# A change to a kernel

A Trainium2 kernel in raw Bass. Each change is traced through the code before it is run; then its result is given, and at the end why.

## The inputs

The reference program's inputs, by name, type and shape:

~~~text
x: float32 [384, 1024]
src: int32 [12672]
dst: int32 [12672]
edge_type_5: int32 [12672]
L0_gnn_edge_type_weights: float32 [4]
L0_gnn_wq: float32 [1024, 1024]
L0_gnn_bq: float32 [1024]
L0_gnn_wk: float32 [1024, 1024]
L0_gnn_bk: float32 [1024]
L0_gnn_wv: float32 [1024, 1024]
L0_gnn_bv: float32 [1024]
L0_gnn_wiq: float32 [1024, 1024]
L0_gnn_biq: float32 [1024]
L0_gnn_wik: float32 [1024, 1024]
L0_gnn_bik: float32 [1024]
L0_gnn_wiv: float32 [1024, 1024]
L0_gnn_biv: float32 [1024]
L0_gnn_wo: float32 [1024, 1024]
L0_gnn_bo: float32 [1024]
L0_ffn_W1: float32 [4096, 1024]
L0_ffn_b1: float32 [4096]
L0_ffn_W2: float32 [1024, 4096]
L0_ffn_b2: float32 [1024]
~~~

## The kernel

This version passes the check below. Parts that the changes do not touch are left out, as marked.

~~~python
import itertools
from contextlib import ExitStack
import concourse.bass as bass
from concourse import mybir
F32 = mybir.dt.float32
F32R = mybir.dt.float32r
BF16 = mybir.dt.bfloat16
F16 = mybir.dt.float16
I32 = mybir.dt.int32
ALU = mybir.AluOpType
ACT = mybir.ActivationFunctionType
AX = mybir.AxisListType
P = 128
N = 384
NT = N // P
D = 1024
KO = D // P
HD = 64
PAIRS = D // (2 * HD)
F = 4 * D
FT = F // P
E = 12672
CH = E // P
CPI = 8
BLOCKS = -(-CH // CPI)
TABLES = 5
CPT = -(-CH // TABLES)
CELL_BLOCKS = (0, 4, *range(CPI, CH, CPI))
COLUMNS = [t * CPT + c for c in range(CPT) for t in range(TABLES) if t * CPT + c < CH]
LOSER = float(1 << 18)
COMPARED = (range(0, 3), range(3, 6), range(6, 8))
STAGE1, STAGE2, STAGE3 = 3 * KO, 4 * KO, 4 * KO + 2 * PAIRS
HALVES = 2 * FT
G_STAGE1, G_VALUES, G_PAIRS = (1, 3, 4, 4, 4, 4, 4, 3), (2, 1, 2, 1, 2, 1, 2, 1), (4, 2, 3, 3, 3, 3, 4, 3)
ETYPES = 4
EPS = 1e-5
UNSET = -3.0e38
NEAREST = 2.0 ** -126
BO_AT = (3, 4, 5)
WO_FIRST = 3
WO_BY_POOL = (3, 4, 6, 7)
WO_IN_SLOT = (1, 2, 0)
H_SCALE = 1024.0
H_SUM_MAX = 1024.0
BANK_PROJ, BANK_SCORE, BANK_TURN, BANK_PV = 0, 3, 5, (2, 7)
BANK_GSUM = 7
BANK_VALUES = (3, 4, 5, 6, 7, 2)
BANK_HID, BANK_Y = 0, 2
VALUE_PARTS = [(n, c) for n in range(NT) for c in range(2)]
H_BANKS = ((2, 7), (0, 1), (2, 7))
O_BANKS = (0, 1, 3, 4, 5, 6)
LAG = 1
TURNS = PAIRS + LAG + 1
Y_PARTS = [(n, c) for n in range(NT) for c in range(2)]
Y_BY_POOL = ((0, 1), (1, 1))
Y_ORDER = (0, 2, 1, 4, 3, 5)
def wait(eng, sem, value):
    if not (isinstance(value, int) and value <= 0):
        eng.wait_ge(sem, value)
def gnn_ffn_kernel(nc, x, edge_rows, edge_cols, edge_w, w_slabs, biases, bo, ffn_slabs, b1, b2, out):
# ... lines 61 to 63 left out
    with ctx:
        def sb(name, shape, dt, scope=ctx):
            return scope.enter_context(nc.sbuf_tensor(name, shape, dt))
        def sem(name):
            return ctx.enter_context(nc.semaphore(name))
        xs = sb("xs", [P, NT, D], F32)
        raw = sb("raw", [P, 3, D], F32)
        w_hi = sb("w_hi", [P, 3, D], F32R)
        w_lo = sb("w_lo", [P, 3, D], F32R)
        hT_hi = sb("hT_hi", [P, KO, N], F32R)
        hT_lo = sb("hT_lo", [P, KO, N], F32R)
        stream = sb("stream", [P, 4, D], F32)
# ... lines 76 to 79 left out
        ones = sb("ones", [P, P], F32)
# ... lines 81 to 85 left out
        gsum = sb("gsum", [P, 2], F32)
        thr = sb("thr", [P, 2], F32)
# ... lines 88 to 126 left out
        wo_hi = sb("wo_hi", [P, KO - 3, D], F32R, late)
        wo_lo = sb("wo_lo", [P, KO - 3, D], F32R, late)
        b2r = sb("b2r", [P, D], F32, late)
        sgn = sb("sgn", [P, 2, 2, D], F16, late)
        tern = sb("tern", [P, 2, 2, D], F16, late)
# ... lines 132 to 137 left out
        bank = [ctx.enter_context(nc.psum_tensor(f"bank{i}", [P, 512], F32)) for i in range(8)]
# ... lines 139 to 141 left out
        key_dram = nc.dram_tensor("key_scratch", [CH * P], F32, kind="Internal").ap()
        tables = [nc.dram_tensor(f"mask_table{t}", [N * N, 1], F32, kind="Internal").ap() for t in range(TABLES)]
# ... lines 144 to 156 left out
        pool_hi, pool_lo = sem("pool_hi"), sem("pool_lo")
        v2_hi_made, v2_lo_made = sem("v2_hi_made"), sem("v2_lo_made")
        wo_lo_made = [sem(f"wo_lo_made{k}") for k in range(3, KO)]
# ... lines 160 to 175 left out
        pv_done, pv_hi, pv_lo = sem("pv_done"), sem("pv_hi"), sem("pv_lo")
        pv_moved, pv_summed = sem("pv_moved"), sem("pv_summed")
        gsum_made, gsum_all = sem("gsum_made"), sem("gsum_all")
# ... lines 179 to 183 left out
        sgn_made, tern_made = sem("sgn_made"), sem("tern_made")
        hid_done, relu_done = sem("hid_done"), sem("relu_done")
        act_hi_made, act_lo_made = sem("act_hi_made"), sem("act_lo_made")
        y_step, y_done, y_scaled, out_done = sem("y_step"), sem("y_done"), sem("y_scaled"), sem("out_done")
# ... lines 188 to 192 left out
        def w2_ready(eng, i, j):
            if i < 2:
                eng.wait_ge(w_lo_made, STAGE2 + 2 * i + j + 1)
            else:
                eng.wait_ge(pool_lo, 2 * i + j - 2 - (i == 2))
        @block.sync
        def _(sp):
# ... lines 200 to 202 left out
            sp.dma_start(rows_i[:], edge_rows).then_inc(rows_in, 16)
            sp.dma_start(raw[:, 0], w_slabs[0]).then_inc(raw_in[0], 16)
            sp.dma_start(cols_i[:], edge_cols).then_inc(edges_in, 16)
            sp.dma_start(bias[:], biases).then_inc(const_in, 16)
            sp.dma_start(raw[:, 1], w_slabs[1]).then_inc(raw_in[1], 16)
            sp.wait_ge(key_made, 1)
            sp.dma_start(key_dram.rearrange("(c p) -> c p", p=P), key_rows[:]).then_inc(key_out, 16)
            def set_table(t):
                sp.dma_start(tables[t].rearrange("(n p m) o -> p n (m o)", n=NT, p=P),
                             (zeros if t else first_table)[:]).then_inc(tables_set[t], 16)
            def fetch_keys(b):
                n = min(CPI, CH - b * CPI)
                wait(sp, keys_used, b - 1)
                sp.dma_start(key_bc[b % 2][:, 0:n * P],
                             key_dram[b * CPI * P:(b * CPI + n) * P].partition_broadcast(P)).then_inc(key_in[b % 2], 16)
            sp.wait_ge(first_made, NT + 1)
            set_table(0)
            sp.wait_ge(key_out, 16)
            fetch_keys(0)
            sp.dma_start(raw[:, 2], w_slabs[2]).then_inc(raw_in[2], 16)
            for t in range(1, 4):
                set_table(t)
            def fetch_gamma(g):
                if g < 3:
                    sp.wait_ge(ln_turned, KO)
                elif g == 3:
                    sp.wait_ge(bo_added, NT)
                else:
                    sp.wait_ge(gamma_done, g - 3)
                sp.dma_start(stream[:, g % 4], ffn_slabs[g]).then_inc(gamma_in[g % 4], 16)
            gammas = itertools.count()
            def fetch_slab(s):
                sp.wait_ge(w_lo_made, s - 2)
                sp.dma_start(raw[:, s % 3], w_slabs[s]).then_inc(raw_in[s % 3], 16)
            for i in range(KO):
                for j in range(3):
# ... lines 239 to 255 left out
            def fetch_pair(i, j):
                if i < 2:
                    sp.wait_ge(w_lo_made, STAGE2 - 2 + 2 * i + j + (i == 1))
                else:
                    w2_ready(sp, i - 1, j)
                slot = (2, 0)[j]
                sp.dma_start(raw[:, slot], w_slabs[STAGE2 + 2 * i + j]).then_inc(raw_in[slot], 16)
            for j in range(2):
                fetch_pair(0, j)
            for _ in range(G_VALUES[KO - 1]):
                fetch_gamma(next(gammas))
            sp.wait_ge(w_lo_made, STAGE2)
            sp.dma_start(raw[:, 1], w_slabs[STAGE3 + 2]).then_inc(raw_in[1], 16)
            for i in range(1, PAIRS + 1):
                for j in range(2):
# ... lines 271 to 282 left out
            for k in range(3, KO):
                slot = WO_IN_SLOT[k % 3]
                if k < 6:
                    sp.wait_ge(pool_lo, (WO_FIRST, 2 * PAIRS - 2, 2 * PAIRS - 1)[k - 3])
                else:
                    sp.wait_ge(wo_lo_made[k - 6], 1)
                sp.dma_start(raw[:, slot], w_slabs[STAGE3 + k]).then_inc(raw_in[slot], 16)
            sp.wait_ge(slab_done, STAGE3)
            sp.dma_start(b2r[:], b2.partition_broadcast(P)).then_inc(b2_in, 16)
            def fetch_ffn(t, u):
                for m in range(2):
                    if isinstance(t, int) and t < 2:
                        sp.wait_ge(gamma_done, HALVES)
                    else:
                        sp.wait_ge(tern_made, t * 2 + m - 3)
                    sp.dma_start(stream[:, 2 * m + u], ffn_slabs[t + m * FT]).then_inc(ffn_in[m][u], 16)
            for u in range(2):
                fetch_ffn(u, u)
# ... lines 301 to 310 left out
        def _(pool):
            g = nc.gpsimd
            g.memset(ones[:], 1.0).then_inc(consts, 1)
            pool.wait_ge(consts, 1)
            g.affine_select(out=ident[:], in_=ones[:], compare_op=ALU.is_equal, fill=0.0, base=0,
# ... lines 316 to 319 left out
            def step(ins):
                pcount[0] += 1
                ins.then_inc(p_pre, 1)
                pool.wait_ge(p_pre, pcount[0])
# ... lines 324 to 330 left out
            step(g.tensor_tensor(ew_n[:, 1], ew_n[:, 0], ew_s[:, 2], ALU.add))
            g.tensor_scalar(ew_n[:, 2], ew_n[:, 1], 8.0, NEAREST, ALU.mult, ALU.max).then_inc(ew_made, 1)
            pool.wait_ge(ew_made, 1)
            step(g.tensor_scalar(on_diag[:], ident[:], ew_n[:, 2, ETYPES - 1:ETYPES], None, ALU.mult))
# ... lines 335 to 338 left out
            pool.wait_ge(w_hi_made, 1)
            g.tensor_tensor(w_lo[:, 0], raw[:, 0], w_hi[:, 0].bitcast(F32), ALU.subtract).then_inc(w_lo_made, 1)
            pool.wait_ge(edges_in, 16)
            step(g.tensor_scalar(value[:], cols_i[:, 2], 0.0, ew_n[:, 2, ETYPES - 1:ETYPES], ALU.is_equal, ALU.mult))
# ... lines 343 to 345 left out
            for c in range(CH):
                t, n = c % TABLES, c // TABLES
                if c in CELL_BLOCKS:
                    pool.wait_ge(cells_made, CELL_BLOCKS.index(c) + 1)
                if n:
                    pool.wait_ge(scattered[t], 16 * n)
                else:
                    pool.wait_ge(tables_set[t], 16)
                g.indirect_dma_start(out=tables[t], out_offset=bass.IndirectOffsetOnAxis(ap=cell[:, c:c + 1], axis=0),
                                     in_=value[:, c:c + 1], in_offset=None, bounds_check=N * N - 1,
                                     oob_is_err=False).then_inc(scattered[t], 16)
            halved = itertools.count(1)
            def split_slot(slot, loads, done):
                pool.wait_ge(raw_in[slot], 16 * loads)
                pool.wait_ge(slab_done, done)
                g.tensor_copy(w_hi[:, slot], raw[:, slot]).then_inc(pool_hi, 1)
                pool.wait_ge(pool_hi, next(halved))
                g.tensor_tensor(w_lo[:, slot], raw[:, slot], w_hi[:, slot].bitcast(F32),
                                ALU.subtract).then_inc(pool_lo, 1)
            def pv_low(f):
                pool.wait_ge(pv_hi, f + 1)
                g.tensor_tensor(hT_lo[:, f], pv_whole[:], hT_hi[:, f].bitcast(F32), ALU.subtract).then_inc(pv_lo, 1)
            for i in range(1, PAIRS):
                split_slot(2, KO + 4 + i, STAGE2 + 2 * i + 1)
                if i > LAG:
                    pv_low(i - LAG - 1)
                split_slot(0, KO + 5 + i, STAGE2 + 2 * i + 2)
                if i == 1:
                    split_slot(1, KO + 4, STAGE2)
            for k in WO_BY_POOL:
                pool.wait_ge(w_hi_made, STAGE2 + 4 + k - 2)
                g.tensor_tensor(wo_lo[:, k - 3], raw[:, WO_IN_SLOT[k % 3]], wo_hi[:, k - 3].bitcast(F32),
                                ALU.subtract).then_inc(wo_lo_made[k - 3], 1)
            pool.wait_ge(b2_in, 16)
            for n in range(NT):
                pool.wait_ge(h2_made[n], 2)
                pool.wait_ge(relu_done, 4 * n + 4)
                g.tensor_tensor(xs[:, n], xs[:, n], b2r[:], ALU.add).then_inc(b2_added, 1)
            pool.wait_ge(b2_added, NT)
            for i, (n, c) in enumerate(Y_BY_POOL):
                at = slice(c * 512, (c + 1) * 512)
                pool.wait_ge(y_scaled, i + 1)
                g.tensor_tensor(xs[:, n, at], xs[:, n, at], raw[:, n, at],
                                ALU.add).then_inc(y_ready[Y_PARTS.index((n, c))], 1)
        @block.scalar
        def _(eng):
            a = nc.scalar
            count = [0]
            def step(ins):
                count[0] += 1
                ins.then_inc(a_pre, 1)
                eng.wait_ge(a_pre, count[0])
# ... lines 398 to 401 left out
            def first_moments():
                eng.wait_ge(x_in[0], 16)
                a.activation(stream[:, 3], xs[:, 0], ACT.Copy, accum_out=sums[:, 0:1]).then_inc(moments, 1)
                eng.wait_ge(moments, 1)
                a.activation(mv[:, 0, 0:1], sums[:, 0:1], ACT.Copy, scale=1.0 / D).then_inc(moments_made, 1)
                a.activation(sums[:, 1:2], sums[:, 0:1], ACT.Copy, scale=-1.0 / D).then_inc(moments, 1)
                eng.wait_ge(moments, 2)
                a.activation(stream[:, 3], xs[:, 0], ACT.Square, bias=sums[:, 1:2],
                             accum_out=sums[:, 2:3]).then_inc(moments, 1)
                eng.wait_ge(moments, 3)
                a.activation(mv[:, 0, 1:2], sums[:, 2:3], ACT.Copy, scale=1.0 / D).then_inc(moments_made, 1)
            first_moments()
            step(a.activation(ew_s[:, 4], ew_s[:, 0], ACT.Sqrt))
            def root(k, tiles):
                eng.wait_ge(var_made, k + 1)
                a.activation(ln_s[:, 1, tiles], ln_s[:, 0, tiles], ACT.Sqrt, scale=0.25).then_inc(sd_made, 1)
            root(0, slice(0, NT))
            def split(s):
                eng.wait_ge(raw_in[s % 3], (s // 3 + 1) * 16)
                wait(eng, slab_done, s - 2)
                a.activation(w_hi[:, s % 3], raw[:, s % 3], ACT.Copy).then_inc(w_hi_made, 1)
            split(0)
            a.activation(ew_s[:, 3], ew_s[:, 0], ACT.Exp, scale=-1.0)
# ... lines 425 to 430 left out
            def magnitudes():
                g = next(gammas)
                eng.wait_ge(gamma_in[g % 4], (g // 4 + 1) * 16)
                a.activation(stream[:, g % 4], stream[:, g % 4], ACT.Abs,
                             accum_out=gacc[:, g:g + 1]).then_inc(gamma_done, 1)
# ... lines 436 to 449 left out
            for b, (n, c) in zip(BANK_VALUES, VALUE_PARTS):
                a.activation(v2[:, n, 4 * c:4 * c + 4, 0:4:3],
                             bank[b][:].rearrange("p (a b c) -> p a b c", a=4, b=2), ACT.Copy).then_inc(v2_hi_made, 1)
            def signs(t, u, m):
                eng.wait_ge(ffn_in[m][u], (t // 2 + 1) * 16 if isinstance(t, int) else t * 8 + 16 - 8 * u)
                wait(eng, tern_made, t * 2 + m - 3)
                a.activation(sgn[:, m, u], stream[:, 2 * m + u], ACT.Sign, bias=thr[:, m:m + 1]).then_inc(sgn_made, 1)
            def split_out(k):
                slot = WO_IN_SLOT[k % 3]
                eng.wait_ge(raw_in[slot], 16 * ((KO + 5, KO + 12, KO + 13)[k % 3] + k // 6))
                eng.wait_ge(slab_done, STAGE3)
                a.activation(wo_hi[:, k - 3], raw[:, slot], ACT.Copy).then_inc(w_hi_made, 1)
            def split_pair(j):
                slot = (2, 0)[j]
                eng.wait_ge(raw_in[slot], 16 * (KO + 4 + j))
                eng.wait_ge(slab_done, STAGE2 + 1 + j)
                a.activation(w_hi[:, slot], raw[:, slot], ACT.Copy).then_inc(w_hi_made, 1)
            def exp(p, k):
                if 0 <= p < PAIRS:
                    eng.wait_ge(score_max, p * 6 + k + 1)
                    a.activation(probs[:, k], probs[:, k], ACT.Exp, bias=sm[:, 0, k:k + 1], scale=-1.0,
                                 accum_out=sm[:, 2, k:k + 1]).then_inc(exped, 1)
            def turn(p, k):
                if 0 <= p < PAIRS:
                    n, h = k // 2, k % 2
                    eng.wait_ge(turned_done, p * 6 + k + 1)
                    a.activation(pT_hi[h][:, :, n * P:(n + 1) * P],
                                 bank[BANK_TURN + (k + 1) % 2][:, 0:N].rearrange("p (a b) -> p a b", a=NT),
                                 ACT.Copy).then_inc(turn_hi, 1)
            def pv_move(p, h):
                if 0 <= p < PAIRS:
                    rows, others = slice(HD * h, HD * h + HD), slice(HD * (1 - h), HD * (1 - h) + HD)
                    eng.wait_ge(pv_done, p * 2 + h + 1)
                    a.activation(pv_tail[rows], bank[BANK_PV[h]][others, 0:N], ACT.Copy).then_inc(pv_moved, 1)
            def pv_out(p):
                if 0 <= p < PAIRS:
                    eng.wait_ge(pv_summed, p * 2 + 2)
                    a.activation(hT_hi[:, p], pv_whole[:], ACT.Copy).then_inc(pv_hi, 1)
            def project_out(i, j):
                if i < PAIRS:
                    eng.wait_ge(slab_done, STAGE2 + 2 * i + j + 1)
                    wait(eng, scored, (i - 2 + j) * 6 + 6)
                    a.activation(qk_hi[i % 2][j][:], bank[BANK_PROJ + j][:, 0:N], ACT.Identity,
                                 bias=bias[:, 3 + j, i:i + 1]).then_inc(proj_hi_made, 1)
            def stage2(i):
                p, f = i - LAG, i - LAG - 1
                def gamma(k):
                    if i < PAIRS and k < G_PAIRS[i]:
                        magnitudes()
                turn(f, 2)
                turn(f, 3)
                gamma(3)
                if i == PAIRS:
                    split_out(3)
                if i == TURNS - 1:
                    split_out(6)
                exp(p, 0)
                exp(p, 1)
                turn(f, 4)
                turn(f, 5)
                if i == PAIRS:
                    split_out(4)
                if i == TURNS - 1:
                    split_out(7)
                    eng.wait_ge(gsum_all, 2)
                    signs(0, 0, 0)
                gamma(2)
                exp(p, 2)
                exp(p, 3)
                if i == PAIRS:
                    split_out(5)
                project_out(i, 0)
                if i == 0:
                    split_pair(0)
                pv_move(f, 0)
                pv_move(f, 1)
                turn(p, 0)
                turn(p, 1)
                gamma(0)
                pv_out(f)
                exp(p, 4)
                exp(p, 5)
                gamma(1)
                project_out(i, 1)
                if i == 0:
                    split_pair(1)
            for i in range(TURNS):
                stage2(i)
            def ln_high(n):
                for half in range(2):
                    eng.wait_ge(ln_turned, KO + 2 * n + half + 1)
                    a.activation(h2_hi[:, half * 4:half * 4 + 4, n * P:(n + 1) * P],
                                 bank[H_BANKS[n][half]][:].rearrange("p (a b) -> p a b", a=4), ACT.Copy,
                                 scale=H_SCALE).then_inc(ln_hi, 1)
            signs(0, 0, 1)
            signs(1, 1, 0)
            root(1, slice(0, 2))
            ln_high(0)
            ln_high(1)
            root(2, slice(2, 3))
            ln_high(2)
            signs(1, 1, 1)
            def relu(t, u):
                eng.wait_ge(hid_done, t + 1)
                wait(eng, act_lo_made, t - 1)
                a.activation(act[:, u], bank[BANK_HID + u][:, 0:N], ACT.Relu, bias=b1s[:, bass.ds(t, 1)],
                             scale=hs[:, 4:5]).then_inc(relu_done, 1)
                eng.wait_ge(relu_done, t + 1)
                wait(eng, y_step, t - 1)
                a.activation(act_hi[:, u], act[:, u], ACT.Copy).then_inc(act_hi_made, 1)
            relu(0, 0)
# ... lines 561 to 572 left out
        def _(dve):
            v = nc.vector
            count = [0]
            def step(ins):
                count[0] += 1
                ins.then_inc(pre, 1)
                dve.wait_ge(pre, count[0])
            def row_keys():
                dve.wait_ge(rows_in, 16)
                v.scalar_tensor_tensor(out=key_rows[:], in0=rows_i[:, 0], scalar=float(N), in1=rows_i[:, 1],
                                       op0=ALU.mult, op1=ALU.add).then_inc(key_made, 1)
            def edge_keys():
                dve.wait_ge(edges_in, 16)
                step(v.scalar_tensor_tensor(out=key_col[:], in0=cols_i[:, 0], scalar=float(N), in1=cols_i[:, 1],
                                            op0=ALU.mult, op1=ALU.add))
            def scales(k, tiles):
                v.tensor_scalar(ln_s[:, 0, tiles], mv[:, tiles, 1], EPS, None, ALU.add).then_inc(var_made, 1)
                dve.wait_ge(sd_made, k + 1)
                step(v.reciprocal(ln_s[:, 2, tiles], ln_s[:, 1, tiles]))
                step(v.tensor_tensor(ln_s[:, 3, tiles], ln_s[:, 2, tiles], ln_s[:, 0, tiles], ALU.mult))
                step(v.scalar_tensor_tensor(out=ln_s[:, 4, tiles], in0=ln_s[:, 3, tiles], scalar=0.25,
                                            in1=ln_s[:, 1, tiles], op0=ALU.mult, op1=ALU.add))
                v.reciprocal(ln_s[:, 5, tiles], ln_s[:, 4, tiles]).then_inc(scale_made, 1)
                dve.wait_ge(scale_made, k + 1)
            def normalized(h, n, half, made):
                at = slice(half * D // 2, (half + 1) * D // 2)
                v.tensor_scalar(h[:, n, at], xs[:, n, at], mv[:, n, 0:1], ln_s[:, 5, n:n + 1], ALU.subtract,
                                ALU.mult).then_inc(made, 1)
            for n in range(1, NT):
                if n == NT - 1:
# ... lines 603 to 614 left out
            def split(s):
                dve.wait_ge(w_hi_made, s + 1)
                v.tensor_tensor(w_lo[:, s % 3], raw[:, s % 3], w_hi[:, s % 3].bitcast(F32),
                                ALU.subtract).then_inc(w_lo_made, 1)
            def compare(b, chunks):
                first, n, keys = b * CPI, min(CPI, CH - b * CPI), key_bc[b % 2]
# ... lines 621 to 623 left out
                if chunks[0] == 0:
                    dve.wait_ge(key_in[b % 2], b // 2 * 16 + 16)
                    wait(dve, cells_made, b + (b > 0))
                for c in chunks:
                    ins = v.scalar_tensor_tensor(out=keys[:, c * P:(c + 1) * P], in0=keys[:, c * P:(c + 1) * P],
                                                 scalar=key_col[:, first + c:first + c + 1], in1=later[:],
                                                 op0=ALU.is_equal, op1=ALU.mult, accum_out=later_n[:, c:c + 1])
                if chunks[-1] == n - 1 or (b == 0 and chunks[-1] == 3):
                    done = chunks[-1] + 1
                    since = 4 if b == 0 and done > 4 else 0
                    ins.then_inc(*((keys_used, 1) if done == n else (first_cells, 1)))
                    if done == n:
                        dve.wait_ge(keys_used, b + 1)
# ... lines 637 to 639 left out
                    v.scalar_tensor_tensor(out=cell[:, at], in0=later_n[:, since:done], scalar=LOSER, in1=key_col[:, at],
                                           op0=ALU.mult, op1=ALU.add).then_inc(cells_made, 1)
            for ko in range(KO):
                dve.wait_ge(ln_hi, ko + 1)
                v.tensor_tensor(hT_lo[:, ko], bank[ko][:, 0:N], hT_hi[:, ko].bitcast(F32),
                                ALU.subtract).then_inc(ln_lo, 1)
            def low_of(out_ap, made, j, b):
                dve.wait_ge(proj_hi_made, made)
                return v.scalar_tensor_tensor(out=out_ap[0], in0=bank[BANK_PROJ + j][:, 0:N], scalar=b,
                                              in1=out_ap[1].bitcast(F32), op0=ALU.add, op1=ALU.subtract)
            def low_q(s):
                i, j = s // 3, s % 3
                low_of((qkv_lo[j][:, i], qkv_hi[j][:, i]), s + 1, j, bias[:, j, i:i + 1]).then_inc(proj_lo_made, 1)
# ... lines 653 to 657 left out
            for s in range(1, STAGE1):
# ... lines 659 to 663 left out
                if s == 2:
                    dve.wait_ge(const_in, 32)
                    step(v.tensor_reduce(hs[:, 0:1], b1c[:], AX.X, ALU.max, apply_absolute_value=True))
                    dve.wait_ge(first_made, NT + 1)
                    v.tensor_scalar(on_diag[:], ones[:], hs[:, 0:1], None, ALU.mult).then_inc(b1_max, 1)
                if s in BO_AT:
                    dve.wait_ge(bo_in, 16)
# ... lines 671 to 674 left out
            def hidden_scale():
                dve.wait_ge(b1_all, 1)
                step(v.tensor_reduce(hs[:, 1:2], bank[BANK_PROJ][:, 0:P], AX.X, ALU.max))
                step(v.tensor_scalar(hs[:, 2:3], hs[:, 1:2], H_SUM_MAX, None, ALU.add))
                step(v.tensor_scalar(hsi[:, 0:1], hs[:, 2:3].bitcast(I32), 23, None, ALU.logical_shift_right))
                step(v.tensor_scalar(hsi[:, 1:2], hsi[:, 0:1], -1.0, 268.0, ALU.mult, ALU.add))
                step(v.tensor_scalar(hsi[:, 2:3], hsi[:, 0:1], 14.0, None, ALU.subtract))
                step(v.tensor_scalar(hs[:, 3:4].bitcast(I32), hsi[:, 1:2], 23, None, ALU.logical_shift_left))
                step(v.tensor_scalar(hs[:, 5:6].bitcast(I32), hsi[:, 2:3], 23, None, ALU.logical_shift_left))
                step(v.tensor_scalar(hs[:, 4:5], hs[:, 3:4], 1.0 / H_SCALE, None, ALU.mult))
                v.tensor_scalar(b1s[:], b1c[:], hs[:, 3:4], None, ALU.mult).then_inc(h_scaled, 1)
            for s in range(STAGE1, STAGE2):
                split(s + 2)
# ... lines 688 to 692 left out
            for k, (b, (n, c)) in enumerate(zip(BANK_VALUES, VALUE_PARTS)):
                dve.wait_ge(v2_hi_made, k + 1)
                v.tensor_tensor(v2[:, n, 4 * c:4 * c + 4, 1:3], bank[b][:].rearrange("p (a b c) -> p a b c", a=4, b=2),
                                v2[:, n, 4 * c:4 * c + 4, 0:4:3].bitcast(F32), ALU.subtract).then_inc(v2_lo_made, 1)
            def make_mask(n):
                dve.wait_ge(table_in[min(n, 1)], 16 * TABLES)
                for t in range(1, TABLES):
                    ins = v.copy_predicated(mask_n[:, n], table_sb[t - 1][:, n].bitcast(I32), table_sb[t - 1][:, n])
                    if t < TABLES - 1:
                        step(ins)
                    else:
                        ins.then_inc(mask_made[n], 1)
            def mask_scores(p, k):
                if 0 <= p < PAIRS:
                    if p == 0:
                        if k % 2 == 0:
                            make_mask(k // 2)
                        dve.wait_ge(mask_made[k // 2], 1)
                    dve.wait_ge(scored, p * 6 + k + 1)
                    v.tensor_tensor_reduce(probs[:, k], bank[BANK_SCORE + k % 2][:, 0:N], mask_n[:, k // 2],
                                           -0.125, 3.4e38, ALU.add, ALU.min, sm[:, 0, k:k + 1]).then_inc(score_max, 1)
            def norm(p, k):
                if 0 <= p < PAIRS:
                    dve.wait_ge(exped, p * 6 + k + 1)
                    v.reciprocal(sm[:, 1, k:k + 1], sm[:, 2, k:k + 1]).then_inc(inv_made, 1)
                    dve.wait_ge(inv_made, p * 6 + k + 1)
                    v.tensor_scalar(probs[:, k], probs[:, k], sm[:, 1, k:k + 1], None, ALU.mult).then_inc(normed, 1)
            def turn(p, k):
                if 0 <= p < PAIRS:
                    n, h = k // 2, k % 2
                    at = slice(n * P, (n + 1) * P)
                    dve.wait_ge(turn_hi, p * 6 + k + 1)
                    v.tensor_tensor(pT_lo[h][:, :, at],
                                    bank[BANK_TURN + (k + 1) % 2][:, 0:N].rearrange("p (a b) -> p a b", a=NT),
                                    pT_hi[h][:, :, at].bitcast(F32), ALU.subtract).then_inc(turn_lo, 1)
            def pv_sum(p, h):
                if 0 <= p < PAIRS:
                    rows = slice(HD * h, HD * h + HD)
                    dve.wait_ge(pv_moved, p * 2 + h + 1)
                    wait(dve, pv_lo, p)
                    v.scalar_tensor_tensor(out=pv_whole[rows], in0=bank[BANK_PV[h]][rows, 0:N],
                                           scalar=bias[rows, 5, p:p + 1], in1=pv_tail[rows],
                                           op0=ALU.add, op1=ALU.add).then_inc(pv_summed, 1)
            def pv_low(p):
                dve.wait_ge(pv_lo, p)
                dve.wait_ge(pv_hi, p + 1)
                v.tensor_tensor(hT_lo[:, p], pv_whole[:], hT_hi[:, p].bitcast(F32), ALU.subtract).then_inc(pv_lo, 1)
            def project_out(i, j):
                if i < PAIRS:
                    low_of((qk_lo[i % 2][j][:], qk_hi[i % 2][j][:]), STAGE1 + 2 * i + j + 1, j,
                           bias[:, 3 + j, i:i + 1]).then_inc(proj_lo_made, 1)
            def split_pair(j):
                slot = (2, 0)[j]
                dve.wait_ge(w_hi_made, STAGE2 + 3 + j)
                v.tensor_tensor(w_lo[:, slot], raw[:, slot], w_hi[:, slot].bitcast(F32),
                                ALU.subtract).then_inc(w_lo_made, 1)
            def sum_magnitudes():
                dve.wait_ge(gamma_done, HALVES)
                for m in range(2):
                    ins = v.tensor_reduce(gsum[:, m:m + 1], gacc[:, m * FT:(m + 1) * FT], AX.X, ALU.add)
                ins.then_inc(gsum_made, 1)
            def thresholds():
                dve.wait_ge(gsum_all, 1)
                step(v.tensor_scalar(gsum[:], bank[BANK_GSUM][:, 0:2], 1.0 / (F * D), None, ALU.mult))
                v.tensor_scalar(thr[:], gsum[:], EPS, 0.5, ALU.add, ALU.mult).then_inc(gsum_all, 1)
            def stage2(i):
                p, f = i - LAG, i - LAG - 1
                turn(f, 2)
                turn(f, 3)
                norm(f, 4)
                norm(f, 5)
                if i == TURNS - 1:
                    thresholds()
                mask_scores(p, 0)
                mask_scores(p, 1)
                turn(f, 4)
                turn(f, 5)
                if i == PAIRS:
                    sum_magnitudes()
                mask_scores(p, 2)
                mask_scores(p, 3)
                norm(p, 0)
                norm(p, 1)
                project_out(i, 0)
                if i == 0:
                    split_pair(0)
                pv_sum(f, 0)
                pv_sum(f, 1)
                if i == PAIRS:
                    dve.wait_ge(w_hi_made, STAGE2 + 4 + 3)
                    v.tensor_tensor(wo_lo[:, 2], raw[:, WO_IN_SLOT[2]], wo_hi[:, 2].bitcast(F32),
                                    ALU.subtract).then_inc(wo_lo_made[2], 1)
                turn(p, 0)
                turn(p, 1)
                mask_scores(p, 4)
                mask_scores(p, 5)
                if f >= PAIRS - 2:
                    pv_low(f)
                norm(p, 2)
                norm(p, 3)
                project_out(i, 1)
                if i == 0:
                    split_pair(1)
            for i in range(TURNS):
                stage2(i)
            def ternary(t, u, m):
                dve.wait_ge(sgn_made, t * 2 + m + 1)
                if m == 0:
                    wait(dve, hid_done, t - 1)
                else:
                    wait(dve, y_step, t - 1)
                v.scalar_tensor_tensor(out=tern[:, m, u], in0=stream[:, 2 * m + u], scalar=thr[:, m:m + 1],
                                       in1=sgn[:, m, u], op0=ALU.is_gt, op1=ALU.min).then_inc(tern_made, 1)
            def residual(k):
                n, c = Y_PARTS[k]
                at = slice(c * 512, (c + 1) * 512)
                dve.wait_ge(bo_added, n + 1)
                dve.wait_ge(o_done, k + 1)
                v.tensor_tensor(xs[:, n, at], xs[:, n, at], bank[O_BANKS[k]][:], ALU.add).then_inc(x_added, 1)
            def statistics(k):
                n, c = Y_PARTS[k]
                dve.wait_ge(x_added, k + 1)
                return v.bn_stats(stats[:, n, c], xs[:, n, c * 512:(c + 1) * 512])
            def ln_low(n):
                for half in range(2):
                    at = (slice(None), slice(half * 4, half * 4 + 4), slice(n * P, (n + 1) * P))
                    dve.wait_ge(ln_hi, KO + 2 * n + half + 1)
                    v.scalar_tensor_tensor(out=h2_lo[at], in0=bank[H_BANKS[n][half]][:].rearrange(
                        "p (a b) -> p a b", a=4), scalar=H_SCALE, in1=h2_hi[at],
                        op0=ALU.mult, op1=ALU.subtract).then_inc(ln_lo, 1)
            ternary(0, 0, 0)
            ternary(0, 0, 1)
            ternary(1, 1, 0)
            for n in range(2):
                residual(2 * n)
                residual(2 * n + 1)
                statistics(2 * n)
                step(statistics(2 * n + 1))
                ins = v.bn_aggr(mv[:, n], stats[:, n])
            step(ins)
            scales(1, slice(0, 2))
            for n in range(2):
                for half in range(2):
                    normalized(raw, n, half, h2_made[n])
            residual(4)
            statistics(4)
# ... lines 839 to 847 left out
            def act_low(t, u):
                dve.wait_ge(act_hi_made, t + 1)
                v.tensor_tensor(act_lo[:, u], act[:, u], act_hi[:, u], ALU.subtract).then_inc(act_lo_made, 1)
            act_low(0, 0)
            ternary(1, 1, 1)
# ... lines 853 to 859 left out
            for k, (n, c) in enumerate(Y_PARTS):
                if (n, c) not in Y_BY_POOL:
                    dve.wait_ge(y_done, k + 1)
                    at = slice(c * 512, (c + 1) * 512)
                    v.scalar_tensor_tensor(out=xs[:, n, at], in0=bank[BANK_Y + 2 * n + c][:], scalar=hs[:, 5:6],
                                           in1=xs[:, n, at], op0=ALU.mult, op1=ALU.add).then_inc(y_ready[k], 1)
        @block.tensor
        def _(pe):
# ... lines 868 to 876 left out
            def passes(outp, l_hi, l_lo, r_hi, r_lo, first, last):
                t_.matmul(outp, l_hi, r_hi, start=first, stop=False)
                t_.matmul(outp, l_hi, r_lo, start=False, stop=False)
                return t_.matmul(outp, l_lo, r_hi, start=False, stop=last)
            def project(j, slot, r_hi, r_lo, kos):
                for ko in kos:
                    w = slice(ko * P, (ko + 1) * P)
                    ins = passes(bank[BANK_PROJ + j][:, 0:N], w_hi[:, slot, w], w_lo[:, slot, w], r_hi[:, ko], r_lo[:, ko],
                                 ko == 0, ko == KO - 1)
                if kos[-1] == KO - 1:
                    ins.then_inc(slab_done, 1)
# ... lines 888 to 900 left out
            def project1(i, j):
                wait(pe, proj_lo_made, i * 3 + j - 2)
                pe.wait_ge(w_lo_made, i * 3 + j + 1)
                project(j, j, hT_hi, hT_lo, range(KO))
# ... lines 905 to 910 left out
            for ko in range(KO):
# ... lines 912 to 919 left out
                if ko == 1:
                    pe.wait_ge(b1_max, 1)
                    pe.wait_ge(proj_lo_made, STAGE1 - 2)
                    t_.transpose(bank[BANK_PROJ][:, 0:P], on_diag[:], ident[:]).then_inc(b1_all, 1)
            def out_part(y, kos):
                n, c = Y_PARTS[y]
                if kos[0] == 0:
                    if y == 0:
                        pe.wait_ge(proj_lo_made, STAGE1 + 2 * PAIRS)
                    elif y == 2:
                        pe.wait_ge(score_max, 6 * PAIRS)
                    elif y == 4:
                        pe.wait_ge(turn_lo, 6 * PAIRS)
                for ko in kos:
                    pe.wait_ge(pv_lo, ko + 1)
                    if ko < 3:
                        pe.wait_ge(pool_lo, (WO_FIRST, 2 * PAIRS - 2, 2 * PAIRS - 1)[ko])
                    else:
                        pe.wait_ge(wo_lo_made[ko - 3], 1)
                    hi, lo = (w_hi[:, WO_IN_SLOT[ko]], w_lo[:, WO_IN_SLOT[ko]]) if ko < 3 else \
                             (wo_hi[:, ko - 3], wo_lo[:, ko - 3])
                    nodes_at, at = slice(n * P, (n + 1) * P), slice(c * 512, (c + 1) * 512)
                    ins = passes(bank[O_BANKS[y]][:], hT_hi[:, ko, nodes_at], hT_lo[:, ko, nodes_at], hi[:, at], lo[:, at],
                                 ko == 0, ko == KO - 1)
                if kos[-1] == KO - 1:
                    ins.then_inc(o_done, 1)
            def proj(i, part):
                j, kos = part // 3, ((0, 1, 2), (3, 4, 5), (6, 7))[part % 3]
                if i < PAIRS:
                    if part % 3 == 0:
                        pe.wait_ge(proj_lo_made, STAGE1 + (2 * i - 1 + j if i else 0))
                        if i == 0 and j == 0:
                            pe.wait_ge(h_scaled, 1)
                        w2_ready(pe, i, j)
                    project(j, (2, 0)[j], qkv_hi[j], qkv_lo[j], kos)
                elif i == PAIRS:
                    for y in range(2):
                        out_part(y, (part,))
            def score(p, n):
                if not 0 <= p < PAIRS:
                    return
                if n == 0:
                    pe.wait_ge(proj_lo_made, STAGE1 + 2 * p + 2)
                    if p == 0:
                        pe.wait_ge(v2_lo_made, len(VALUE_PARTS))
                wait(pe, score_max, p * 6 + 2 * n)
                at = slice(n * P, (n + 1) * P)
                (q_hi, k_hi), (q_lo, k_lo) = qk_hi[p % 2], qk_lo[p % 2]
# ... lines 968 to 974 left out
            def turn(p, k):
                if not 0 <= p < PAIRS:
                    return
                pe.wait_ge(normed, p * 6 + k + 1)
                wait(pe, turn_lo, p * 6 + k - 1)
                for n in range(NT):
                    ins = t_.transpose(bank[BANK_TURN + (k + 1) % 2][:, n * P:(n + 1) * P],
                                       probs[:, k, n * P:(n + 1) * P], ident[:])
                ins.then_inc(turned_done, 1)
            def pv(p, h):
                if not 0 <= p < PAIRS:
                    return
                pe.wait_ge(turn_lo, p * 6 + 5 + h)
                wait(pe, pv_summed, p * 2 - 1 + h)
                if p == PAIRS - 1 and h == 1:
                    pe.wait_ge(gsum_all, 2)
                for m in range(NT):
                    for part in (pT_hi[h], pT_lo[h]):
                        ins = t_.matmul(bank[BANK_PV[h]][:, 0:N], v2_of[h][:, m, p], part[:, m],
                                        start=m == 0 and part is pT_hi[h], stop=m == NT - 1 and part is pT_lo[h])
                ins.then_inc(pv_done, 1)
            def stage2(i):
                p, f = i - LAG, i - LAG - 1
                proj(i, 0)
                score(p, 0)
                proj(i, 1)
                turn(f, 4)
                turn(f, 5)
                score(p, 1)
                proj(i, 2)
                pv(f, 0)
                pv(f, 1)
                turn(p, 0)
                turn(p, 1)
                proj(i, 3)
                score(p, 2)
                proj(i, 4)
                proj(i, 5)
                turn(p, 2)
                turn(p, 3)
            for i in range(TURNS - 1):
                stage2(i)
            last = PAIRS - 1
            for y in range(2):
                out_part(y, (6,))
            pe.wait_ge(gsum_made, 1)
            pe.wait_ge(pv_summed, 2 * PAIRS - 2)
            t_.matmul(bank[BANK_GSUM][:, 0:2], ones[:], gsum[:], start=True, stop=True).then_inc(gsum_all, 1)
            out_part(2, range(4))
            turn(last, 4)
            turn(last, 5)
            out_part(2, range(4, 7))
            out_part(3, range(3))
            pv(last, 0)
            pv(last, 1)
            out_part(3, range(3, 7))
            out_part(4, range(2))
            def turn_tile(n):
                for half in range(2):
                    pe.wait_ge(h2_made[n], half + 1)
                    if n == 2:
                        pe.wait_ge(ln_lo, KO + half + 1)
                    for k in range(4):
                        ko = half * 4 + k
                        ins = t_.transpose(bank[H_BANKS[n][half]][:, k * P:(k + 1) * P], raw[:, n, ko * P:(ko + 1) * P],
                                           ident[:])
                    ins.then_inc(ln_turned, 1)
            def hidden(t, u, nodes_from=0, nodes_to=N, kos=range(KO)):
                pe.wait_ge(tern_made, t * 2 + 1)
                wait(pe, relu_done, t - 1)
                at = slice(nodes_from, nodes_to)
                for ko in kos:
                    for part, h in enumerate((h2_hi, h2_lo)):
                        ins = t_.matmul(bank[BANK_HID + u][:, at], tern[:, 0, u, ko * P:(ko + 1) * P], h[:, ko, at],
                                        start=(ko == 0 and part == 0), stop=(ko == KO - 1 and part == 1))
                if nodes_to == N and kos[-1] == KO - 1:
                    ins.then_inc(hid_done, 1)
            for y in range(4):
                out_part(y, (KO - 1,))
            out_part(4, range(2, KO))
            out_part(5, range(6))
            turn_tile(0)
            out_part(5, range(6, KO))
            turn_tile(1)
            pe.wait_ge(ln_lo, KO + 4)
            hidden(0, 0, 0, 2 * P)
            hidden(1, 1, 0, 2 * P)
            turn_tile(2)
            for half in range(2):
                pe.wait_ge(ln_lo, KO + 5 + half)
                hidden(0, 0, 2 * P, N, range(half * 4, half * 4 + 4))
            hidden(1, 1, 2 * P)
            def output(t, u, first=False, last=False):
                pe.wait_ge(tern_made, t * 2 + 2)
                pe.wait_ge(act_lo_made, t + 1)
                for n in range(NT):
# ... lines 1071 to 1079 left out
                if not last:
                    ins.then_inc(y_step, 1)
            output(0, 0, first=True)
            with pe.Fori(1, FT // 2) as i:
# ... lines 1084 to 1090 left out
def kernel(x, src, dst, edge_type_5, L0_gnn_edge_type_weights, L0_gnn_wq, L0_gnn_bq, L0_gnn_wk, L0_gnn_bk,
# ... lines 1092 to 1096 left out
    def slabs(w):
        w = np.asarray(w)
        o, i = w.shape
        return w.reshape(o // P, P, i // P, P).transpose(0, 3, 2, 1).reshape(o // P, P, i)
    def turns(*ws):
        s = np.stack([slabs(w) for w in ws], axis=1)
        return s.reshape(-1, P, D)
    def columns(a):
        return np.ascontiguousarray(np.asarray(a).reshape(-1, P).T)
# ... lines 1106 to 1108 left out
    def chunks(a):
        return np.asarray(a).reshape(CH, P)[COLUMNS]
# ... lines 1111 to 1123 left out
    args = [nc.dram_tensor(k, v.shape, mybir.dt.from_np(v.dtype), kind="ExternalInput").ap() for k, v in arrays.items()]
    out = nc.dram_tensor("out", (N, D), F32, kind="ExternalOutput").ap()
# ... lines 1126 to 1129 left out
~~~

## The check

Each version is built for the chip and then run in the instruction-level simulator with its race detector on. The run must end, and the outputs must be finite and agree with the reference within bounds. A version can fail by a data race, a semaphore race, a deadlock, NaN or inf, wrong values, a read of memory that it has not written, or a refusal by the build. The simulator fills memory that was never written with NaN and refuses most reads of bytes that still belong to an earlier tile.

## Change 1, to the kernel above

~~~diff
--- before.py
+++ after.py
@@ -21,14 +21,14 @@
 FT = F // P
 E = 12672
 CH = E // P
-CPI = 8
+CPI = 9
 BLOCKS = -(-CH // CPI)
 TABLES = 5
 CPT = -(-CH // TABLES)
 CELL_BLOCKS = (0, 4, *range(CPI, CH, CPI))
 COLUMNS = [t * CPT + c for c in range(CPT) for t in range(TABLES) if t * CPT + c < CH]
 LOSER = float(1 << 18)
-COMPARED = (range(0, 3), range(3, 6), range(6, 8))
+COMPARED = (range(0, 3), range(3, 6), range(6, 9))
 STAGE1, STAGE2, STAGE3 = 3 * KO, 4 * KO, 4 * KO + 2 * PAIRS
 HALVES = 2 * FT
 G_STAGE1, G_VALUES, G_PAIRS = (1, 3, 4, 4, 4, 4, 4, 3), (2, 1, 2, 1, 2, 1, 2, 1), (4, 2, 3, 3, 3, 3, 4, 3)
@@ -355,13 +355,18 @@
                                      in_=value[:, c:c + 1], in_offset=None, bounds_check=N * N - 1,
                                      oob_is_err=False).then_inc(scattered[t], 16)
             halved = itertools.count(1)
+            def pieces(n):
+                return [slice(j * D // n, (j + 1) * D // n) for j in range(n)]
             def split_slot(slot, loads, done):
                 pool.wait_ge(raw_in[slot], 16 * loads)
                 pool.wait_ge(slab_done, done)
-                g.tensor_copy(w_hi[:, slot], raw[:, slot]).then_inc(pool_hi, 1)
+                for at in pieces(2):
+                    ins = g.tensor_copy(w_hi[:, slot, at], raw[:, slot, at])
+                ins.then_inc(pool_hi, 1)
                 pool.wait_ge(pool_hi, next(halved))
-                g.tensor_tensor(w_lo[:, slot], raw[:, slot], w_hi[:, slot].bitcast(F32),
-                                ALU.subtract).then_inc(pool_lo, 1)
+                for at in pieces(4):
+                    ins = g.tensor_tensor(w_lo[:, slot, at], raw[:, slot, at], w_hi[:, slot, at].bitcast(F32), ALU.subtract)
+                ins.then_inc(pool_lo, 1)
             def pv_low(f):
                 pool.wait_ge(pv_hi, f + 1)
                 g.tensor_tensor(hT_lo[:, f], pv_whole[:], hT_hi[:, f].bitcast(F32), ALU.subtract).then_inc(pv_lo, 1)
@@ -374,8 +379,10 @@
                     split_slot(1, KO + 4, STAGE2)
             for k in WO_BY_POOL:
                 pool.wait_ge(w_hi_made, STAGE2 + 4 + k - 2)
-                g.tensor_tensor(wo_lo[:, k - 3], raw[:, WO_IN_SLOT[k % 3]], wo_hi[:, k - 3].bitcast(F32),
-                                ALU.subtract).then_inc(wo_lo_made[k - 3], 1)
+                for at in pieces(4):
+                    ins = g.tensor_tensor(wo_lo[:, k - 3, at], raw[:, WO_IN_SLOT[k % 3], at],
+                                          wo_hi[:, k - 3, at].bitcast(F32), ALU.subtract)
+                ins.then_inc(wo_lo_made[k - 3], 1)
             pool.wait_ge(b2_in, 16)
             for n in range(NT):
                 pool.wait_ge(h2_made[n], 2)
@@ -502,7 +509,8 @@
                 if i == PAIRS:
                     split_out(3)
                 if i == TURNS - 1:
-                    split_out(6)
+                    eng.wait_ge(gsum_all, 2)
+                    signs(0, 0, 0)
                 exp(p, 0)
                 exp(p, 1)
                 turn(f, 4)
@@ -510,14 +518,13 @@
                 if i == PAIRS:
                     split_out(4)
                 if i == TURNS - 1:
-                    split_out(7)
-                    eng.wait_ge(gsum_all, 2)
-                    signs(0, 0, 0)
+                    signs(0, 0, 1)
                 gamma(2)
                 exp(p, 2)
                 exp(p, 3)
                 if i == PAIRS:
                     split_out(5)
+                    split_out(6)
                 project_out(i, 0)
                 if i == 0:
                     split_pair(0)
@@ -530,6 +537,8 @@
                 exp(p, 4)
                 exp(p, 5)
                 gamma(1)
+                if i == PAIRS:
+                    split_out(7)
                 project_out(i, 1)
                 if i == 0:
                     split_pair(1)
@@ -541,7 +550,6 @@
                     a.activation(h2_hi[:, half * 4:half * 4 + 4, n * P:(n + 1) * P],
                                  bank[H_BANKS[n][half]][:].rearrange("p (a b) -> p a b", a=4), ACT.Copy,
                                  scale=H_SCALE).then_inc(ln_hi, 1)
-            signs(0, 0, 1)
             signs(1, 1, 0)
             root(1, slice(0, 2))
             ln_high(0)
@@ -705,7 +713,7 @@
             def mask_scores(p, k):
                 if 0 <= p < PAIRS:
                     if p == 0:
-                        if k % 2 == 0:
+                        if k in (2, 4):
                             make_mask(k // 2)
                         dve.wait_ge(mask_made[k // 2], 1)
                     dve.wait_ge(scored, p * 6 + k + 1)
@@ -753,8 +761,16 @@
                 ins.then_inc(gsum_made, 1)
             def thresholds():
                 dve.wait_ge(gsum_all, 1)
-                step(v.tensor_scalar(gsum[:], bank[BANK_GSUM][:, 0:2], 1.0 / (F * D), None, ALU.mult))
+                step(v.tensor_scalar(gsum[:], bank[BANK_GSUM][:, N:N + 2], 1.0 / (F * D), None, ALU.mult))
                 v.tensor_scalar(thr[:], gsum[:], EPS, 0.5, ALU.add, ALU.mult).then_inc(gsum_all, 1)
+            def ternary(t, u, m):
+                dve.wait_ge(sgn_made, t * 2 + m + 1)
+                if m == 0:
+                    wait(dve, hid_done, t - 1)
+                else:
+                    wait(dve, y_step, t - 1)
+                v.scalar_tensor_tensor(out=tern[:, m, u], in0=stream[:, 2 * m + u], scalar=thr[:, m:m + 1],
+                                       in1=sgn[:, m, u], op0=ALU.is_gt, op1=ALU.min).then_inc(tern_made, 1)
             def stage2(i):
                 p, f = i - LAG, i - LAG - 1
                 turn(f, 2)
@@ -763,12 +779,15 @@
                 norm(f, 5)
                 if i == TURNS - 1:
                     thresholds()
+                    ternary(0, 0, 0)
                 mask_scores(p, 0)
                 mask_scores(p, 1)
                 turn(f, 4)
                 turn(f, 5)
                 if i == PAIRS:
                     sum_magnitudes()
+                if i == TURNS - 1:
+                    ternary(0, 0, 1)
                 mask_scores(p, 2)
                 mask_scores(p, 3)
                 norm(p, 0)
@@ -776,6 +795,7 @@
                 project_out(i, 0)
                 if i == 0:
                     split_pair(0)
+                    make_mask(0)
                 pv_sum(f, 0)
                 pv_sum(f, 1)
                 if i == PAIRS:
@@ -795,14 +815,6 @@
                     split_pair(1)
             for i in range(TURNS):
                 stage2(i)
-            def ternary(t, u, m):
-                dve.wait_ge(sgn_made, t * 2 + m + 1)
-                if m == 0:
-                    wait(dve, hid_done, t - 1)
-                else:
-                    wait(dve, y_step, t - 1)
-                v.scalar_tensor_tensor(out=tern[:, m, u], in0=stream[:, 2 * m + u], scalar=thr[:, m:m + 1],
-                                       in1=sgn[:, m, u], op0=ALU.is_gt, op1=ALU.min).then_inc(tern_made, 1)
             def residual(k):
                 n, c = Y_PARTS[k]
                 at = slice(c * 512, (c + 1) * 512)
@@ -820,8 +832,6 @@
                     v.scalar_tensor_tensor(out=h2_lo[at], in0=bank[H_BANKS[n][half]][:].rearrange(
                         "p (a b) -> p a b", a=4), scalar=H_SCALE, in1=h2_hi[at],
                         op0=ALU.mult, op1=ALU.subtract).then_inc(ln_lo, 1)
-            ternary(0, 0, 0)
-            ternary(0, 0, 1)
             ternary(1, 1, 0)
             for n in range(2):
                 residual(2 * n)
@@ -986,6 +996,9 @@
                     return
                 pe.wait_ge(turn_lo, p * 6 + 5 + h)
                 wait(pe, pv_summed, p * 2 - 1 + h)
+                if p == PAIRS - 2 and h == 1:
+                    pe.wait_ge(gsum_made, 1)
+                    t_.matmul(bank[BANK_GSUM][:, N:N + 2], ones[:], gsum[:], start=True, stop=True).then_inc(gsum_all, 1)
                 if p == PAIRS - 1 and h == 1:
                     pe.wait_ge(gsum_all, 2)
                 for m in range(NT):
@@ -1015,20 +1028,15 @@
             for i in range(TURNS - 1):
                 stage2(i)
             last = PAIRS - 1
-            for y in range(2):
-                out_part(y, (6,))
-            pe.wait_ge(gsum_made, 1)
-            pe.wait_ge(pv_summed, 2 * PAIRS - 2)
-            t_.matmul(bank[BANK_GSUM][:, 0:2], ones[:], gsum[:], start=True, stop=True).then_inc(gsum_all, 1)
             out_part(2, range(4))
             turn(last, 4)
             turn(last, 5)
             out_part(2, range(4, 7))
-            out_part(3, range(3))
+            for y in range(2):
+                out_part(y, (6,))
             pv(last, 0)
             pv(last, 1)
-            out_part(3, range(3, 7))
-            out_part(4, range(2))
+            out_part(3, range(7))
             def turn_tile(n):
                 for half in range(2):
                     pe.wait_ge(h2_made[n], half + 1)
@@ -1051,7 +1059,7 @@
                     ins.then_inc(hid_done, 1)
             for y in range(4):
                 out_part(y, (KO - 1,))
-            out_part(4, range(2, KO))
+            out_part(4, range(KO))
             out_part(5, range(6))
             turn_tile(0)
             out_part(5, range(6, KO))
~~~

### Trace

1. The diff, hunk by hunk.
   - `CPI` becomes 9 and `COMPARED[2]` becomes `range(6, 9)`. This touches `BLOCKS`, `CELL_BLOCKS`, `key_bc`, `later_n`, `keys_used` and `cells_made`.
   - Pool `split_slot` and the `WO_BY_POOL` loop are cut into pieces of `w_hi`, `w_lo` and `wo_lo`, with one increment each of `pool_hi`, `pool_lo` and `wo_lo_made`.
   - ACT: `split_out(6)` and `split_out(7)` move from stage 9 to stage 8; `signs(0,0,0)` and `signs(0,0,1)` move to earlier places in stage 9.
   - DVE: `make_mask(0)` moves to stage 0. `thresholds` reads bank 7 columns 384:386. `ternary(0,0,0)` and `(0,0,1)` move into stage 9.
   - PE: the gsum matmul moves into `pv(6, 1)`, and the tail is reordered across `out_part(0..4)`.

2. Block counts. CH = 99, so BLOCKS = 11 and every block has n = 9. `CELL_BLOCKS` = (0, 4, 9, 18, ..., 90). Block 0 gives two `cells_made` increments and each later block gives one. For c = 9 Pool waits `index(9) + 1` = 3, which is the value after block 1. For c = 90 it waits 12 = 2 + 10. DVE waits `b + (b > 0)` before block b: 2 for b = 1 and 11 for b = 10, both made by then. `chunks[-1] == n - 1` is met by `range(6, 9)`, and the three ranges cover 0..8. Key DMAs cover 9*128 words, and 11*9*128 = 12672 = E exactly. The compare schedule, the block 0 calls and the `key_bc` size are left out. If `key_bc` is sized by CPI, growth is 1 KiB over two buffers. The printed part closes.

3. Pool pieces. `pieces(2)` gives 0:512 and 512:1024; `pieces(4)` gives four runs of 256. Together they cover D. Only the last piece increments. Could the increment arrive before an earlier piece has landed? The Trainium skill's GPSIMD page says each core starts the next instruction only after its own share of the last, and an instruction completes when all eight cores have drained. The last piece's completion therefore covers the earlier ones. Pieces of one batch write disjoint bytes, and the subtracts read `w_hi` after `pool.wait_ge(pool_hi, next(halved))`. Counts stay at one per split, 15 `pool_lo` in all.

4. `split_out(6)` and `(7)` in stage 8. `w_hi_made` is STAGE2+4 after both `split_pair` calls; k = 3, 4, 5, 6, 7 then give +5 to +9 in unchanged order. Pool waits `STAGE2 + 4 + k - 2`: +5, +6, +8, +9. DVE waits +7 for k = 5. All match.
   Can ACT block itself? `split_out(6)` needs the slot 1 load, which SP issues after `wo_lo_made[0]`. Pool makes that after `split_out(3)`, earlier in the same ACT stage, and after its own loop, whose last needs are `slab_done` STAGE3 and `pv_hi` 6, both from stage 7. SP before k = 6 needs `pool_lo` 15, also from that loop. `split_out(7)` needs `wo_lo_made[1]`, from `split_out(4)`. No edge leads back to later ACT work. Loads into slots 1 and 2 wait for Pool's subtract, which waited for ACT's read, so raw is not overwritten early.
   `raw_in[1]` target is 16*(13+1) and `raw_in[2]` target is 16*(20+1), unchanged.

5. The gsum matmul. PE stage 8 has f = 6. `pv(6, 1)` waits `turn_lo` 42 and `pv_summed` 12, then `gsum_made` 1. DVE stage 8 issues `turn(6,4)`, `turn(6,5)`, then `sum_magnitudes`; before those it needs only scores (7,0) and (7,1). Score (7,0) precedes `turn(6,4)` on PE. Is (7,1) a cycle? `score(7, 0)` covers k = 0 and 1, since `score(p, n)` waits on `6p + 2n` and so handles two heads. There is none. `gamma_done` 64: G sums are 27 + 12 + 25 = 64, all by ACT stage 7.

6. Bank 7 contents. `pv_summed` 12 means DVE and ACT have finished reading `pv(5, 1)`. The gsum matmul writes columns 384:386; then `pv(6, 1)` with `start` clears the bank's bits and writes 0:384. Does it destroy the sums? The Trainium skill's PSUM page states that `first_mm` clears bits, not data, and unwritten bytes stay readable. No later matmul accumulates on 384:386 before `thresholds` has read them.
   DVE reads them in stage 9, after its own `pv_sum(6, 1)`, which waited `pv_moved` 14, which followed `pv_done` 14. So no PE write to bank 7 is in flight. The next bank 7 write, `pv(7, 1)`, waits `gsum_all` 2, after `thresholds` has read. ACT's `pv_move(6, 1)` precedes `pv_moved` 14. No collision. The rewrite of `gsum` follows `gsum_all` 1, the completion of the matmul that read it.

7. Removed tail waits. `gsum_made` and `pv_summed` 14 guarded the old matmul. `pv(7, 0)` and `pv(7, 1)` still wait `pv_summed` 13 and 14. Tail `out_part` uses banks 0, 1, 3, 4, 5, 6 only, so it needs neither.

8. Stage 9 order. DVE: `norm(7,4)`, `norm(7,5)`, `thresholds`, `ternary(0,0,0)`. ACT: `turn(7,2)`, `turn(7,3)`, wait `gsum_all` 2, `signs(0,0,0)`. DVE reaches `thresholds` after `turn(7,3)`, which needs only ACT's earlier turns. `signs` also needs the ffn load; SP reaches it after `wo_lo_made[1]`, `slab_done` and `gamma_done`, all from stage 8 or before. `ternary(0,0,0)` waits `sgn_made` 1, which follows `gsum_all` 2, so DVE's read of `thr` is ordered after its write. `signs(0,0,1)` follows ACT `turn(7,5)`, and `ternary(0,0,1)` follows DVE `turn(7,5)`. Both increment sequences keep order 1, 2, 3. `ternary` is defined before use.
   `tern` lies in the late scope and is written somewhat earlier. Its underlying earlier buffer is left out; `wo_hi` of the same scope is written already after `slab_done` STAGE3.

9. PE tail. `out_part(2, range(4))` waits `score_max` 48, which DVE stage 8 reaches. ko = 6 needs `pv_lo` 7 (DVE `pv_low(6)` in stage 8, after ACT `pv_out(6)`) and `wo_lo_made[3]`. `turn(7,4)` waits `normed` 47, issued before `thresholds`. Then outputs 0 and 1 take ko = 6, followed by `pv(7, *)`, `out_part(3, range(7))`, and ko = 7 for y = 0..3. `out_part(4, range(KO))` has `kos[0] == 0`, so `turn_lo` 48 is waited. Each y covers ko 0..7 once in order, and `o_done` increments stay in y order 0..5. Bank 4 for y = 3 is free through the y = 2 wait.

10. `make_mask(0)` in DVE stage 0. It waits `table_in[0]` 80. `mask_scores(0, 0)` then finds `mask_made[0]` at 1, and k = 2, 4 make masks 1 and 2, so each is made once. Could the load depend on later DVE work? Scatters need `cells_made`, done before this stage. The load's issue lines are left out. A cycle would arise only if they followed `fetch_pair(2, 1)`, which waits for `w_lo_made` STAGE2+4 from `split_pair(1)`, later in stage 0. `fetch_pair(1, *)` needs only STAGE2+1 and +2, already reached. Printed lines show no such edge, but this stays the main exposure.

11. Weighing. No certain fault was found. The riskiest new access is the gsum pair beside the `pv(6, 1)` group in bank 7. It is closed by `pv_sum`'s wait on `pv_moved` before the read and by `pe.wait_ge(gsum_all, 2)` before the next write. The remaining risks are a deadlock at the earlier mask and the unseen compare schedule. The forecast is that the version passes.

Verdict before the run: it passes the check (chance of passing: 77 in 100).

### Result

The version passed the check.

## Why change 1 passed

A near version failed with a data race:

~~~text
PsumBankConflict: PSUM bank conflict (core 0): Activation READ(bank7) and the earlier PE WRITE(bank7) both use PSUM bank 7, partitions 0-31, and nothing orders them: the earlier instruction is PE instruction #1496 and engine Activation is only synchronized with PE instructions through #1495.
Prior Instruction I-4112 :  PE Matmult wait:S[gsum_made]>=1 out=[dt.float32@bank7_set+384:[[512, 128], [1, 2]]] in=[dt.float32@gsum_set:[[2, 128], [1, 2]], dt.float32@ones_set:[[128, 128], [1, 128]]] start_tensor_calc=True stop_tensor_calc=True tile_size=(128, 128) tile_position=(0, 0)  update:S[gsum_all]++1
[cut]
~~~

From that version to this one:

~~~diff
--- before.py
+++ after.py
@@ -997,4 +997,9 @@
                 pe.wait_ge(turn_lo, p * 6 + 5 + h)
                 wait(pe, pv_summed, p * 2 - 1 + h)
+                if p == PAIRS - 2 and h == 1:
+                    pe.wait_ge(gsum_made, 1)
+                    t_.matmul(bank[BANK_GSUM][:, N:N + 2], ones[:], gsum[:], start=True, stop=True).then_inc(gsum_all, 1)
+                if p == PAIRS - 1 and h == 1:
+                    pe.wait_ge(gsum_all, 2)
                 for m in range(NT):
                     for part in (pT_hi[h], pT_lo[h]):
@@ -1013,7 +1018,4 @@
                 pv(f, 0)
                 pv(f, 1)
-                if i == PAIRS:
-                    pe.wait_ge(gsum_made, 1)
-                    t_.matmul(bank[BANK_GSUM][:, N:N + 2], ones[:], gsum[:], start=True, stop=True).then_inc(gsum_all, 1)
                 turn(p, 0)
                 turn(p, 1)
~~~

The tightest place is bank 7 around the gsum matmul. ACT's `pv_move(6, 1)` reads `bank[BANK_PV[1]]` and waits only `pv_done` 14. In this version the matmul is issued inside `pv(6, 1)`, before that group, and `pv_done` 14 rides on the group's last matmul. The Trainium skill states that matmuls complete in program order, so the wait covers the gsum write too.

In the near version the matmul stood after `pv(f, 1)` under `if i == PAIRS:`. `pv_done` 14 then said nothing of it, and ACT could read while PE wrote columns 384:386. The message says this: Activation is synchronized only "through #1495" and the writer is #1496. The reader is likely `pv_move(6, 1)`, since its `others` rows are 0 to 63; the cut text does not name it.

The rule, from the message and the skill's PSUM page, is per bank and quadrant, so disjoint columns do not help. The sums survive because `start=True` clears bits, not data. DVE reads them after `pv_sum(6, 1)`.

The next write, `pv(7, 1)`, waits `gsum_all` 2. Its `turn_lo` 48 wait also follows `thresholds` on DVE, so the second added wait looks redundant; removing it alone is not run.

On a chip. No chip run of this version is shown, and a pass in the simulator leaves that open.

The trace in hindsight. Step 6 decided it: matmul before the group, `pv_done` 14 before ACT's read, `gsum_all` 2 before `pv(7, 1)`. Step 5 is false where it says "before those it needs only scores (7,0) and (7,1)": DVE stage 8 also runs `turn(f, 2)`, `turn(f, 3)`, `norm(f, 4)` and `norm(f, 5)` first, with waits on `turn_hi` 39 and 40 and `exped` 41 and 42. PE's `turn(6, 2)` and `turn(6, 3)` stand in stage 7, so no cycle follows. Steps 2, 8 and 10 rested on left-out lines: the compare schedule, the buffer under `tern`, and the issue of the table loads. The pass settles these in the simulator: no deadlock at the earlier `make_mask(0)` and no reported race on `tern`.

To carry over. When a matmul is moved into a bank that another group shares, check whether every other engine's wait for that group also covers the moved matmul; disjoint columns of one bank do not separate the accesses.
